# A change to a kernel

A Trainium2 kernel in raw Bass. Each change is traced through the code before it is run; then its result is given, and at the end why.

## The inputs

From the reference program:

~~~python
kernel_name = 'mk_vit_tower_d1_tok_img256_r4_06f017'
~~~

The reference program's inputs, by name, type and shape:

~~~text
x: float32 [32, 3, 64, 64]
L0_tok_W: float32 [64, 768]
L0_tok_b: float32 [64]
L0_attn_ln_g: float32 [64]
L0_attn_ln_b: float32 [64]
L0_attn_w_qkv: float32 [64, 768]
L0_attn_w_out: float32 [256, 64]
L0_attn_b_out: float32 [64]
L0_attn_res_kernel: float32 [8, 1, 33, 1]
L0_ffn_Wg: float32 [64, 8]
L0_ffn_bg: float32 [8]
L0_ffn_W1: float32 [8, 64, 128]
L0_ffn_b1: float32 [8, 128]
L0_ffn_W2: float32 [8, 128, 64]
L0_ffn_b2: float32 [8, 64]
~~~

## The kernel

This version passes the check below. Parts that the changes do not touch are left out, as marked.

~~~python
from contextlib import ExitStack
import numpy as np
import concourse.bass as bass
from concourse import mybir
F32 = mybir.dt.float32
BF16 = mybir.dt.bfloat16
F16 = mybir.dt.float16
ALU = mybir.AluOpType
ACT = mybir.ActivationFunctionType
AX = mybir.AxisListType.X
IMAGES = 32
TOKENS = 16
PADS = 112
ROWS = TOKENS + 1
PER_TILE = 7
TILES = -(-IMAGES // PER_TILE)
D = 64
HEADS = 8
DH = 32
CHUNKS = 6
EXPERTS = 8
HIDDEN = 128
ITERS = 6
EPS = 1e-5
BLOCKS = [min(PER_TILE, IMAGES - PER_TILE * t) for t in range(TILES)]
R = [ROWS * n for n in BLOCKS]
OFF = [ROWS * PER_TILE * t for t in range(TILES)]
RMAX = R[0]
ALL_ROWS = ROWS * IMAGES
C = HEADS * ROWS
WIDE = 128
ALPHA = 3.5
FAR = float(2.0 ** 100)
# ... lines 34 to 36 left out
CST = dict(ident=128, blocks=RMAX, wcol=ROWS, wsym=ROWS, eye=ROWS, selw=PER_TILE, winv=ROWS,
           before=EXPERTS * EXPERTS, farl=RMAX, farr=RMAX)
def starts(widths):
    out, at = {}, 0
    for name, w in widths.items():
        out[name] = (at, at + w)
        at += w
    return out, at
def vit_layer(nc, x_in, p128_in, p65_in, p119_in, b2_in, cst_in, out):
    with ExitStack() as ctx:
        def sb(name, shape, dt=F32):
            return ctx.enter_context(nc.sbuf_tensor(name, shape, dt))
        def sem(name):
            return ctx.enter_context(nc.semaphore(name))
# ... lines 51 to 60 left out
        def v128(name):
            return p128[:, col128[name][0]:col128[name][1]]
        def v65(name, rows=D):
            return p65[0:rows, col65[name][0]:col65[name][1]]
        def v119(name):
            return p119[:, col119[name][0]:col119[name][1]]
        def const(name, rows=128):
            return cst[0:rows, colc[name][0]:colc[name][1]]
        tokw = v128("tokw").rearrange("p (c e) -> p c e", c=CHUNKS)
# ... lines 70 to 75 left out
        toep = v119("toep").rearrange("p (h c) -> p h c", h=HEADS)
        ident = const("ident")
        h = sb("h", [RMAX, TILES, D])
        base = sb("base", [RMAX, TILES, D])
        h2 = sb("h2", [RMAX, TILES, D])
        conv = sb("conv", [RMAX, TILES, D])
        att = sb("att", [RMAX, D])
        resT = sb("resT", [D, ALL_ROWS])
        stats = sb("stats", [RMAX, TILES, 6])
        moments = sb("moments", [RMAX, TILES, 2])
        powarg = sb("powarg", [RMAX, TILES, 2])
        rstd = sb("rstd", [RMAX, TILES, 2])
        exponent = sb("exponent", [RMAX, 2])
        warm = sb("warm", [RMAX, 2])
        xc = sb("xc", [RMAX, TILES, D])
        xnT = sb("xnT", [128, ALL_ROWS])
        qT = sb("qT", [128, 2, 2, RMAX])
        kT = sb("kT", [128, 2, 2, 4, RMAX])
        wvo = sb("wvo", [128, HEADS * D])
        v = sb("v", [RMAX, TILES, HEADS * D])
        score = sb("score", [RMAX, 2, HEADS, ROWS])
        smax = sb("smax", [RMAX, 2, HEADS])
        e = sb("e", [RMAX, 2, HEADS, ROWS])
        z = sb("z", [RMAX, 2, HEADS])
        rz = sb("rz", [RMAX, 2, HEADS])
        a = sb("a", [RMAX, TILES, HEADS, ROWS])
        peaks = sb("peaks", [RMAX, 2, TILES])
        colw = sb("colw", [PER_TILE, TILES, HEADS, ROWS])
        peak = sb("peak", [RMAX, 2])
# ... lines 105 to 107 left out
        rscale = sb("rscale", [RMAX, 1])
        ones2 = sb("ones2", [2, RMAX])
        bd = sb("bd", [RMAX, TILES, 2, HEADS, WIDE], F16)
        bd2 = sb("bd2", [RMAX, TILES, 2, HEADS, WIDE], F16)
        aT = sb("aT", [RMAX, TILES, 2, HEADS, WIDE], F16)
        a16 = sb("a16", [RMAX, TILES, 2, HEADS, ROWS], F16)
        x16 = sb("x16", [RMAX, TILES, 2, HEADS, ROWS], F16)
        x2_16 = sb("x2_16", [RMAX, TILES, 2, HEADS, ROWS], F16)
        w16 = sb("w16", [RMAX, TILES, 2, HEADS, ROWS], F16)
        eye16 = sb("eye16", [RMAX, ROWS], F16)
        blocks16 = sb("blocks16", [RMAX, RMAX], F16)
        ident16 = sb("ident16", [128, 128], F16)
        v3 = sb("v3", [RMAX, TILES, 3, HEADS * D], BF16)
        vrest = sb("vrest", [RMAX, 2, HEADS * D])
        toepbd = sb("toepbd", [RMAX, HEADS, RMAX])
        xm = sb("xm", [RMAX, TILES, HEADS, ROWS])
        xw = sb("xw", [RMAX, TILES, HEADS, ROWS])
        yv3 = sb("yv3", [RMAX, 2, 3, HEADS * D], BF16)
        yvrest = sb("yvrest", [RMAX, 2, HEADS * D])
        farl = sb("farl", [128, RMAX], BF16)
        farr = sb("farr", [128, 4, RMAX], BF16)
        zn = sb("zn", [RMAX, TILES, D])
        zT = sb("zT", [128, TILES, RMAX])
        gate = sb("gate", [RMAX, EXPERTS])
        ahead = sb("ahead", [RMAX, 2, EXPERTS, EXPERTS])
        rank = sb("rank", [RMAX, EXPERTS])
# ... lines 134 to 139 left out
        ps = ctx.enter_context(nc.psum_tensor("ps", [128, 8, 512], F32))
        def bank(b, rows, cols):
            return ps[0:rows, b, 0:cols]
        B_EMB, B_XT, B_QK, B_V = 0, 1, 1, 2
        B_SCORE = 3
        B_GRAM = 5
        B_AT = 6
        B_WVO, B_PEAK, B_TOEP = 3, 0, 1
        def B_ITER(t): return 2 + t
        def B_YV(t): return t % 2
        B_ATT, B_FFN, B_MISC, B_UP, B_PICK = 2, 2, 3, 4, 6
        AT_FFN = 3 * D
# ... lines 152 to 165 left out
        conv_read, base_complete = sem("conv_read"), sem("base_complete")
        setup_done, choose_step = sem("setup_done"), sem("choose_step")
        emb_read, arg_ready, xc_ready = sem("emb_read"), sem("arg_ready"), sem("xc_ready")
        k_ready, score_ready, score_read = sem("k_ready"), sem("score_ready"), sem("score_read")
        a_ready, abd_ready = sem("a_ready"), sem("abd_ready")
        peak_ready, peakd_ready = sem("peak_ready"), sem("peakd_ready")
        ah_ready = sem("ah_ready")
        al_ready = sem("al_ready")
        x_ready, xbd_ready, w_ready, x2l_ready, x2bd_ready = (sem(n) for n in (
            "x_ready", "xbd_ready", "w_ready", "x2l_ready", "x2bd_ready"))
        xh_ready, x2h_ready, wh_ready = sem("xh_ready"), sem("x2h_ready"), sem("wh_ready")
        xl_ready, wl_ready = sem("xl_ready"), sem("wl_ready")
        x2bd_act_ready = sem("x2bd_act_ready")
        v_cut, v_cut_step = sem("v_cut"), sem("v_cut_step")
        yv1_ready, yvrest_ready, yv2_ready, yv3_ready = (sem(n) for n in (
            "yv1_ready", "yvrest_ready", "yv2_ready", "yv3_ready"))
        h2_read, arg2_ready, zn_ready = sem("h2_read"), sem("arg2_ready"), sem("zn_ready")
        gate_read, pick_ready, pickT_ready, hidm_ready, res_ready = (sem(n) for n in (
            "gate_read", "pick_ready", "pickT_ready", "hidm_ready", "res_ready"))
        wvo_ready, xnT_ready, qk_ready, v_ready, e_ready = (sem(n) for n in (
# ... lines 186 to 191 left out
        def x_tile(t, c):
            at = CHUNKS * OFF[t] + c * R[t]
            return x_sb[:, at:at + R[t]]
        def blocks(t, ap):
            return ap[:, :, None, :].broadcast_to([R[t], ap.shape[1], BLOCKS[t], ROWS])
        def mask(t, heads=HEADS):
            m = const("blocks", R[t])[:, 0:R[t]].rearrange("p (g c) -> p g c", c=ROWS)
            return m[:, None, :, :].broadcast_to([R[t], heads, BLOCKS[t], ROWS])
        def spread(engine_tt, dst, src, t, n):
            r = slice(0, R[t])
            shape = [R[t], 2 * HEADS, n, ROWS]
            m = blocks16[r, 0:n * ROWS].rearrange("p (g c) -> p g c", c=ROWS)
            return engine_tt(
                dst[r, t, :, :, 0:n * ROWS].rearrange("p s h (g c) -> p (s h) g c", c=ROWS),
                src[r, t].rearrange("p s h c -> p (s h) c")[:, :, None, :].broadcast_to(shape),
                m[:, None, :, :].broadcast_to(shape), ALU.mult)
        def by_image(ap):
            return ap.rearrange("p h (g c) -> p h g c", c=ROWS)
        ACT_BLOCKS = 2
        block = ctx.enter_context(nc.Block())
        fills = [("exponent", exponent[:], -0.5), ("xnT", xnT[:], 0.0), ("p65", p65[D:, :], 0.0),
                 ("wvo", wvo[D:, :], 0.0), ("kT", kT[:], 0.0),
                 ("peaks", peaks[:], 0.0), ("ones2", ones2[:], 1.0),
                 ("b2", b2[:], 0.0), ("pickT", pickT[:], 0.0),
                 ("pickTb", pickTb[:], 0.0),
                 ("bd", bd[:, 0:TILES - 1, :, :, RMAX:], 0.0), ("bd", bd[:, TILES - 1, :, :, R[-1]:], 0.0),
                 ("aT", aT[:, 0:TILES - 1, :, :, RMAX:], 0.0), ("aT", aT[:, TILES - 1, :, :, R[-1]:], 0.0),
                 ("v", v[64:RMAX, TILES - 1, :], 0.0), ("base", base[64:RMAX, TILES - 1, :], 0.0),
                 ("bd2", bd2[:, 0:TILES - 1, :, :, RMAX:], 0.0), ("bd2", bd2[:, TILES - 1, :, :, R[-1]:], 0.0),
                 ("zT", zT[D:, :, :], 0.0), ("zT", zT[D:D + 1, :, :], 1.0)]
        def filled(name):
            return max(n + 1 for n, fill in enumerate(fills) if fill[0] == name)
        @block.sync
        def _(sp):
            sp.dma_start(p128[:, 0:CHUNKS * D], p128_in[:, 0:CHUNKS * D]).then_inc(tokw_loaded, 16)
            for t in range(TILES):
                cols = slice(CHUNKS * OFF[t], CHUNKS * (OFF[t] + R[t]))
                sp.dma_start(x_sb[:, cols], x_in[:, cols]).then_inc(x_in_sem[t], 16)
            sp.wait_ge(pool_setup, filled("p65"))
            bias_row = slice(col65["wg"][0], n65)
            sp.dma_start(p65[D:D + 1, bias_row], p65_in[D:D + 1, bias_row]).then_inc(bias_loaded, 16)
            sp.wait_ge(pool_setup, filled("b2"))
            sp.dma_start(b2[0:EXPERTS, :], b2_in).then_inc(bias_loaded, 16)
            for t in range(TILES):
                sp.wait_ge(res_ready, t + 1)
                cols = slice(OFF[t], OFF[t] + R[t])
                sp.dma_start(out[:, cols], resT[:, cols]).then_inc(stored, 16)
            sp.wait_ge(stored, 16 * TILES)
        @block.gpsimd
        def _(pool):
            def fill(n):
                if n:
                    pool.wait_ge(pool_setup, n)
                nc.gpsimd.memset(fills[n][1], fills[n][2]).then_inc(pool_setup, 1)
            def rstd_of(t):
                r = slice(0, R[t])
                pool.wait_ge(arg_ready, 2 * (t + 1))
                nc.gpsimd.tensor_tensor(rstd[r, t, :], powarg[r, t, :], exponent[r, :],
                                        ALU.pow).then_inc(rstd_ready, 1)
# ... lines 251 to 253 left out
            def base_of(t):
                r = slice(0, R[t])
                if t == 0:
                    pool.wait_ge(p119_loaded, 16)
                pool.wait_ge(xc_ready, 2 * (t + 1))
                nc.gpsimd.tensor_tensor(base[r, t, :], h[r, t, :], v119("bout")[r, :],
                                        ALU.add).then_inc(base_step, 1)
                pool.wait_ge(base_step, t + 1)
                nc.gpsimd.tensor_tensor(base[r, t, :], base[r, t, :], h2[r, t, :],
                                        ALU.add).then_inc(base_ready, 1)
            def cut_v(t):
                r = slice(0, R[t])
                pool.wait_ge(v_ready, t + 1)
                nc.gpsimd.tensor_copy(v3[r, t, 0], v[r, t]).then_inc(v_cut_step, 1)
                pool.wait_ge(v_cut_step, 3 * t + 1)
                nc.gpsimd.tensor_tensor(vrest[r, t % 2], v[r, t], v3[r, t, 0], ALU.subtract).then_inc(v_cut_step, 1)
                pool.wait_ge(v_cut_step, 3 * t + 2)
                nc.gpsimd.tensor_copy(v3[r, t, 1], vrest[r, t % 2]).then_inc(v_cut_step, 1)
                pool.wait_ge(v_cut_step, 3 * t + 3)
                nc.gpsimd.tensor_tensor(v3[r, t, 2], vrest[r, t % 2], v3[r, t, 1], ALU.subtract).then_inc(v_cut, 1)
            pool.wait_ge(pool_setup, first)
            rstd_of(0)
            for s in range(TILES + 1):
                if s + 1 < TILES:
                    rstd_of(s + 1)
                if s == 0:
                    for n in range(first, len(fills)):
                        fill(n)
                    pool.wait_ge(pool_setup, len(fills))
                if s >= 1:
                    cut_v(s - 1)
            for t in range(TILES):
                base_of(t)
            def second_x(t, count):
                pool.wait_ge(xh_ready, count)
                nc.gpsimd.tensor_tensor(x16[0:R[t], t, 1], xm[0:R[t], t], x16[0:R[t], t, 0], ALU.subtract
                                        ).then_inc(xl_ready, 1)
            for t in range(TILES):
                second_x(t, t + 1)
            with pool.Fori(0, ITERS) as it:
                for t in range(TILES):
                    pool.wait_ge(wh_ready, it * TILES + (t + 1))
                    nc.gpsimd.tensor_tensor(w16[0:R[t], t, 1], xw[0:R[t], t], w16[0:R[t], t, 0], ALU.subtract
                                            ).then_inc(wl_ready, 1)
                for t in range(TILES):
                    second_x(t, it * TILES + (TILES + t + 1))
            pool.wait_ge(conv_read, 1)
            pool.wait_ge(base_ready, TILES)
            nc.gpsimd.tensor_tensor(base[:, :, :], base[:, :, :], conv[:, :, :], ALU.add).then_inc(base_complete, 1)
            def third_yv(t):
                r, p = slice(0, R[t]), t % 2
                pool.wait_ge(yv2_ready, t + 1)
                nc.gpsimd.tensor_tensor(yv3[r, p, 2], yvrest[r, p], yv3[r, p, 1], ALU.subtract
                                        ).then_inc(yv3_ready, 1)
            third_yv(0)
            third_yv(1)
            for t in range(TILES):
                r = slice(0, R[t])
                pool.wait_ge(arg2_ready, t + 1)
                nc.gpsimd.tensor_tensor(rstd[r, t, 0:1], powarg[r, t, 0:1], exponent[r, 0:1],
                                        ALU.pow).then_inc(rstd2_ready, 1)
                if t + 2 < TILES:
                    third_yv(t + 2)
        @block.scalar
        def _(act):
# ... lines 319 to 330 left out
            def turned(t):
                if t == 0:
                    act.wait_ge(p65_loaded, 16)
                    act.wait_ge(pool_setup, filled("xnT"))
                act.wait_ge(xt_done, t + 1)
                cols = slice(OFF[t], OFF[t] + R[t])
                nc.scalar.activation(
                    xnT[0:D, cols].rearrange("p (n s) -> p n s", s=ROWS)[:, :, 1:ROWS],
                    bank(B_XT, D, R[t]).rearrange("p (n s) -> p n s", s=ROWS)[:, :, 1:ROWS],
                    ACT.Identity, bias=ln[:, 1:2], scale=ln[:, 0:1]).then_inc(xnT_ready, 1)
            def q_k_out(t):
                p = t % 2
                if t == 0:
                    act.wait_ge(pool_setup, filled("kT"))
                    act.wait_ge(wvo_done, 1)
                    nc.scalar.copy(wvo[0:D, :], bank(B_WVO, D, HEADS * D)).then_inc(wvo_ready, 1)
                act.wait_ge(qk_done, t + 1)
                if t >= 2:
# ... lines 349 to 357 left out
            def v_out(t):
                r = slice(0, R[t])
                act.wait_ge(v_done, t + 1)
                nc.scalar.copy(v[r, t, :], bank(B_V, R[t], HEADS * D)).then_inc(v_ready, 1)
            def softmax_exp(t):
                act.wait_ge(score_ready, t + 1)
                nc.scalar.activation(e[0:R[t], t % 2], score[0:R[t], t % 2], ACT.Exp).then_inc(e_ready, 1)
            def first_a(t):
                act.wait_ge(a_ready, 2 * t + 1)
                nc.scalar.copy(a16[0:R[t], t, 0], a[0:R[t], t]).then_inc(ah_ready, 1)
            def gram_out(t):
                act.wait_ge(gram_done, t + 1)
                nc.scalar.copy(colw[0:BLOCKS[t], t], bank(B_GRAM, BLOCKS[t], C).rearrange(
                    "p (h c) -> p h c", c=ROWS)).then_inc(cols_ready, 1)
                nc.scalar.copy(xm[0:R[t], t], ps[0:R[t], B_GRAM, C:2 * C].rearrange(
                    "p (h c) -> p h c", c=ROWS)).then_inc(gram_read, 1)
            def turned_a(t, part):
                if t == 0 and part == 0:
                    act.wait_ge(pool_setup, filled("aT"))
                act.wait_ge(at_done, 2 * t + part + 1)
                nc.scalar.copy(aT[0:R[t], t, part, :, 0:R[t]],
                               ps[0:R[t], B_AT + part, :].bitcast(F16).rearrange("p (h n) -> p h n", h=HEADS)[:, :, 0:R[t]]
                               ).then_inc(at_ready, 1)
# ... lines 381 to 393 left out
                if s >= 2:
                    turned_a(s - 2, 1)
                if s < TILES:
                    v_out(s)
            act.wait_ge(toep_done, 1)
            nc.scalar.copy(conv[:, :, :], bank(B_TOEP, RMAX, TILES * D).rearrange("p (t d) -> p t d", t=TILES)
                           ).then_inc(conv_read, 1)
            def spread_last(dst, src, t):
                r = slice(0, R[t])
                for g in range(BLOCKS[t] - ACT_BLOCKS, BLOCKS[t]):
                    last = nc.scalar.activation(
                        dst[r, t, :, :, ROWS * g:ROWS * g + ROWS].rearrange("p s h c -> p (s h) c"),
                        src[r, t].rearrange("p s h c -> p (s h) c"), ACT.Copy,
                        scale=const("blocks", R[t])[:, ROWS * g:ROWS * g + 1])
                return last
            def first_x(t, count):
                act.wait_ge(x_ready, count)
                nc.scalar.copy(x16[0:R[t], t, 0], xm[0:R[t], t]).then_inc(xh_ready, 1)
            def spread_x(t, count):
                act.wait_ge(xl_ready, count)
                spread_last(bd, x16, t).then_inc(xbd_act_ready, 1)
            def first_x2_w(t, count):
                r = slice(0, R[t])
                act.wait_ge(w_ready, count)
                nc.scalar.activation(x2_16[r, t, 0], ps[r, B_ITER(t), 0:C].rearrange("p (h c) -> p h c", c=ROWS),
                                     ACT.Copy, scale=-1.0 / 7.0).then_inc(x2h_ready, 1)
                nc.scalar.copy(w16[r, t, 0], xw[r, t]).then_inc(wh_ready, 1)
            def spread_x2(t, count):
                act.wait_ge(x2l_ready, count)
                spread_last(bd2, x2_16, t).then_inc(x2bd_act_ready, 1)
            for t in range(TILES):
                first_x(t, t + 1)
                if t >= 1:
                    spread_x(t - 1, t)
            with act.Fori(0, ITERS) as it:
                for t in range(TILES):
                    first_x2_w(t, it * TILES + (t + 1))
                    if t == 0:
                        spread_x(TILES - 1, it * TILES + TILES)
                    else:
                        spread_x2(t - 1, it * TILES + t)
                for t in range(TILES):
                    first_x(t, it * TILES + (TILES + t + 1))
                    if t == 0:
                        spread_x2(TILES - 1, it * TILES + TILES)
                    else:
                        spread_x(t - 1, it * TILES + (TILES + t))
            spread_x(TILES - 1, (ITERS + 1) * TILES)
            def first_yv(t):
                act.wait_ge(yv_done, t + 1)
                if t >= 2:
                    act.wait_ge(att_done, t - 1)
                nc.scalar.activation(yv3[0:R[t], t % 2, 0], bank(B_YV(t), R[t], HEADS * D), ACT.Copy,
                                     scale=1.0 / ALPHA).then_inc(yv1_ready, 1)
            def second_yv(t):
                act.wait_ge(yvrest_ready, t + 1)
                nc.scalar.copy(yv3[0:R[t], t % 2, 1], yvrest[0:R[t], t % 2]).then_inc(yv2_ready, 1)
            def gelu(t, half):
                act.wait_ge(up_done, 2 * t + half + 1)
                if t >= 2 and half == 0:
                    act.wait_ge(hidm_ready, 2 * (t - 1))
                nc.scalar.activation(hid[:, t % 2, 4 * half:4 * half + 4, 0:R[t]],
                                     bank(B_UP + half, HIDDEN, 4 * R[t]).rearrange("p (e n) -> p e n", e=4),
                                     ACT.Gelu).then_inc(hid_ready, 1)
            def pick_out(t):
                p = t % 2
                act.wait_ge(pickT_done, t + 1)
                if t >= 2:
                    act.wait_ge(ffn_done, t - 1)
                src = bank(B_MISC, EXPERTS, R[t])
                nc.scalar.copy(pickTb[0:EXPERTS, p, 0:R[t]], src).then_inc(pickT_ready, 1)
                nc.scalar.copy(pickT[0:EXPERTS, p, 0:R[t]], src).then_inc(pickT_ready, 1)
            def z_out(t):
                act.wait_ge(zt_done, t + 1)
                nc.scalar.copy(zT[0:D, t, 0:R[t]], bank(B_MISC, D, R[t])).then_inc(zT_ready, 1)
            def result(t):
                act.wait_ge(ffn_done, t + 1)
                nc.scalar.copy(resT[:, OFF[t]:OFF[t] + R[t]], ps[0:D, B_FFN, AT_FFN:AT_FFN + R[t]]).then_inc(res_ready, 1)
            for t in range(2):
                first_yv(t)
# ... lines 474 to 489 left out
        def _(dve):
            steps = [0]
            def own(instruction):
                steps[0] += 1
                instruction.then_inc(dve_step, 1)
                dve.wait_ge(dve_step, steps[0])
            tt, ts, stt = nc.vector.tensor_tensor, nc.vector.tensor_scalar, nc.vector.scalar_tensor_tensor
            def layernorm_stats(t, src):
                r = slice(0, R[t])
                own(nc.vector.bn_stats(stats[r, t, :], src))
                own(nc.vector.bn_aggr(moments[r, t, :], stats[r, t, :]))
            def masks():
                dve.wait_ge(cst_loaded, 16)
                nc.vector.tensor_copy(farl[:, :], const("farl")).then_inc(setup_done, 1)
                nc.vector.tensor_copy(farr[:, :, :], const("farr")[:, None, :].broadcast_to([128, 4, RMAX])
                                      ).then_inc(setup_done, 1)
                nc.vector.tensor_copy(blocks16[:, :], const("blocks", RMAX)).then_inc(setup_done, 1)
                nc.vector.tensor_copy(ident16[:, :], ident).then_inc(setup_done, 1)
            def other_constants():
                nc.vector.tensor_copy(onehot[:, :, :],
                                      ident[:, 0:EXPERTS][:, :, None].broadcast_to([128, EXPERTS, HIDDEN])).then_inc(setup_done, 1)
                nc.vector.tensor_copy(eye16[:, :], const("eye", RMAX)).then_inc(setup_done, 1)
                dve.wait_ge(p119_loaded, 16)
                tt(by_image(toepbd[:, :, :]), blocks(0, toep), mask(0), ALU.mult).then_inc(setup_done, 1)
            def embed(t):
                r = slice(0, R[t])
                if t == 0:
                    dve.wait_ge(tokb_loaded, 16)
                dve.wait_ge(emb_done, t + 1)
                tt(h[r, t, :], bank(B_EMB, R[t], D), v119("tokb")[r, :], ALU.add).then_inc(emb_read, 1)
                dve.wait_ge(emb_read, t + 1)
                layernorm_stats(t, h[r, t, :])
                ts(powarg[r, t, 0:1], moments[r, t, 1:2], EPS, None, ALU.add).then_inc(arg_ready, 1)
                ts(powarg[r, t, 1:2], moments[r, t, 1:2], 1.0 + EPS, EPS * EPS, ALU.mult, ALU.add
                   ).then_inc(arg_ready, 1)
            def normalise(t):
                r = slice(0, R[t])
                dve.wait_ge(rstd_ready, t + 1)
                ts(xc[r, t, :], h[r, t, :], moments[r, t, 0:1], rstd[r, t, 1:2], ALU.subtract, ALU.mult
                   ).then_inc(xc_ready, 1)
                ts(h2[r, t, :], h[r, t, :], moments[r, t, 0:1], rstd[r, t, 0:1], ALU.subtract, ALU.mult
                   ).then_inc(xc_ready, 1)
            def scores_out(t):
# ... lines 533 to 536 left out
                for c in range(2):
                    dve.wait_ge(score_done, 2 * t + c + 1)
                    nc.vector.tensor_reduce(
                        score[r, p, 4 * c:4 * c + 4, :],
                        bank(B_SCORE + c, R[t], 4 * R[t]).rearrange("p (h g c) -> p h c g", h=4, c=ROWS),
                        AX, ALU.max).then_inc(score_read, 1)
                dve.wait_ge(score_read, 2 * (t + 1))
                own(nc.vector.tensor_reduce(smax[r, p, :], score[r, p], AX, ALU.max))
                tt(score[r, p], score[r, p], smax[r, p, :, None].broadcast_to([R[t], HEADS, ROWS]),
                   ALU.subtract).then_inc(score_ready, 1)
            def softmax(t):
                r = slice(0, R[t])
# ... lines 549 to 555 left out
                own(tt(e[r, p], e[r, p], rz[r, p, :, None].broadcast_to([R[t], HEADS, ROWS]), ALU.mult))
                tt(a[r, t], e[r, p], wsym, ALU.mult).then_inc(a_ready, 1)
                own(nc.vector.tensor_reduce(z[r, p, :], e[r, p], AX, ALU.add))
                nc.vector.tensor_reduce(peaks[r, 0, t:t + 1], z[r, p, :], AX, ALU.max).then_inc(a_ready, 1)
            def spread_a(t):
                r = slice(0, R[t])
                if t == 0:
                    dve.wait_ge(setup_done, 4)
                dve.wait_ge(ah_ready, t + 1)
                tt(a16[r, t, 1], a[r, t], a16[r, t, 0], ALU.subtract).then_inc(al_ready, 1)
                dve.wait_ge(al_ready, t + 1)
                spread(tt, bd, a16, t, BLOCKS[t]).then_inc(abd_ready, 1)
            embed(0)
            masks()
            normalise(0)
            for s in range(TILES + 2):
# ... lines 572 to 581 left out
                if 1 <= s <= TILES:
                    if s == 1:
                        dve.wait_ge(pool_setup, filled("peaks"))
                    softmax(s - 1)
            def column_peaks(tiles, rows):
                n = len(tiles)
                t0 = tiles[0]
                own(tt(colw[0:rows, t0:t0 + n].rearrange("p t h c -> p (t h) c"),
                       colw[0:rows, t0:t0 + n].rearrange("p t h c -> p (t h) c"),
                       const("winv", rows)[:, None, :].broadcast_to([rows, n * HEADS, ROWS]), ALU.mult))
                own(nc.vector.tensor_reduce(peaks[0:rows, 1, t0:t0 + n],
                                            colw[0:rows, t0:t0 + n].rearrange("p t h c -> p t (h c)"),
                                            AX, ALU.max))
            dve.wait_ge(cols_ready, TILES - 1)
            dve.wait_ge(a_ready, 2 * TILES)
            column_peaks(range(TILES - 1), PER_TILE)
            dve.wait_ge(cols_ready, TILES)
            column_peaks([TILES - 1], BLOCKS[-1])
            nc.vector.tensor_reduce(peak[:, :], peaks[:, :, :], AX, ALU.max).then_inc(peak_ready, 1)
            dve.wait_ge(peakT_done, 1)
            own(nc.vector.tensor_reduce(peak2[:, :], bank(B_PEAK, 2, RMAX), AX, ALU.max))
            ts(peakd[:, :], ident[0:2, 0:2], peak2[:, 0:1], None, ALU.mult).then_inc(peakd_ready, 1)
            dve.wait_ge(peakb_done, 1)
            own(nc.vector.tensor_reduce(scale[:, :], bank(B_PEAK, RMAX, 2), AX, ALU.mult))
            own(nc.vector.reciprocal(rscale[:, :], scale[:, :]))
            def new_x(t, count):
                r = slice(0, R[t])
                prod = ps[r, B_ITER(t), C:2 * C].rearrange("p (h c) -> p h c", c=ROWS)
                dve.wait_ge(prod_done, count)
                stt(xm[r, t], xm[r, t], 13.0 / 4.0, prod, ALU.mult, ALU.add).then_inc(x_ready, 1)
            def spread_x(t, count):
                dve.wait_ge(xl_ready, count)
                spread(tt, bd, x16, t, BLOCKS[t] - ACT_BLOCKS).then_inc(xbd_ready, 1)
            def new_w(t, count):
                r = slice(0, R[t])
                dve.wait_ge(x2_done, count)
                stt(xw[r, t], ps[r, B_ITER(t), 0:C].rearrange("p (h c) -> p h c", c=ROWS), 2.0 / 49.0, xm[r, t],
                    ALU.mult, ALU.subtract).then_inc(w_ready, 1)
            def second_x2(t, count):
                r = slice(0, R[t])
                dve.wait_ge(x2h_ready, count)
                stt(x2_16[r, t, 1], ps[r, B_ITER(t), 0:C].rearrange("p (h c) -> p h c", c=ROWS), -1.0 / 7.0,
                    x2_16[r, t, 0], ALU.mult, ALU.subtract).then_inc(x2l_ready, 1)
            def spread_x2(t, count):
                dve.wait_ge(x2l_ready, count)
                spread(tt, bd2, x2_16, t, BLOCKS[t] - ACT_BLOCKS).then_inc(x2bd_ready, 1)
            dve.wait_ge(gram_read, TILES)
            dve.wait_ge(at_done, 2 * TILES)
            for t in range(TILES):
                r = slice(0, R[t])
                ts(xm[r, t], xm[r, t], rscale[r, 0:1], ALPHA, ALU.mult, ALU.mult).then_inc(x_ready, 1)
                if t >= 1:
                    spread_x(t - 1, t)
            with dve.Fori(0, ITERS) as it:
                for t in range(TILES):
                    new_w(t, it * TILES + (t + 1))
                    if t == 0:
                        spread_x(TILES - 1, it * TILES + TILES)
                    else:
                        second_x2(t - 1, it * TILES + t)
                        spread_x2(t - 1, it * TILES + t)
                for t in range(TILES):
                    if t == 0:
                        second_x2(TILES - 1, it * TILES + TILES)
                    new_x(t, it * TILES + (t + 1))
                    if t == 0:
                        spread_x2(TILES - 1, it * TILES + TILES)
                    else:
                        spread_x(t - 1, it * TILES + (TILES + t))
            spread_x(TILES - 1, (ITERS + 1) * TILES)
            def rest_of_yv(t):
                r = slice(0, R[t])
                p = t % 2
                dve.wait_ge(yv1_ready, t + 1)
                if t >= 2:
                    dve.wait_ge(yv3_ready, t - 1)
                stt(yvrest[r, p], bank(B_YV(t), R[t], HEADS * D), 1.0 / ALPHA, yv3[r, p, 0], ALU.mult, ALU.subtract
                    ).then_inc(yvrest_ready, 1)
            def attention_out(t):
                r = slice(0, R[t])
                dve.wait_ge(att_done, t + 1)
                nc.vector.tensor_reduce(att[r], bank(B_ATT, R[t], 3 * D).rearrange("p (j d) -> p d j", j=3),
                                        AX, ALU.add).then_inc(h2_read, 1)
                dve.wait_ge(h2_read, t + 1)
                if t == 0:
                    dve.wait_ge(base_complete, 1)
                own(tt(h2[r, t, :], base[r, t, :], att[r], ALU.add))
                layernorm_stats(t, h2[r, t, :])
                ts(powarg[r, t, 0:1], moments[r, t, 1:2], EPS, None, ALU.add).then_inc(arg2_ready, 1)
            def normalise_h2(t):
                r = slice(0, R[t])
                dve.wait_ge(rstd2_ready, t + 1)
                ts(zn[r, t, :], h2[r, t, :], moments[r, t, 0:1], rstd[r, t, 0:1], ALU.subtract, ALU.mult
                   ).then_inc(zn_ready, 1)
            def choose(t):
                r = slice(0, R[t])
                shape = [R[t], EXPERTS, EXPERTS]
                dve.wait_ge(gate_done, t + 1)
                nc.vector.tensor_copy(gate[r, :], bank(B_MISC, R[t], EXPERTS)).then_inc(gate_read, 1)
                dve.wait_ge(gate_read, t + 1)
                other = gate[r, None, :].broadcast_to(shape)
                mine = gate[r, :, None].broadcast_to(shape)
                tied = ahead[r, 1]
                tt(ahead[r, 0], other, mine, ALU.is_gt).then_inc(choose_step, 1)
                own(tt(tied, other, mine, ALU.is_equal))
                own(tt(tied, tied, const("before", R[t]).rearrange("p (e j) -> p e j", e=EXPERTS), ALU.mult))
                dve.wait_ge(choose_step, t + 1)
                own(nc.vector.tensor_reduce(rank[r, :], ahead[r].rearrange("p k e j -> p e k j"),
                                            mybir.AxisListType.XY, ALU.add))
                ts(pick[r, t, :], rank[r, :], 2.0, None, ALU.is_lt).then_inc(pick_ready, 1)
            def pick_hidden(t, half):
                p = t % 2
                dve.wait_ge(pickb_done, 2 * t + half + 1)
                dve.wait_ge(hid_ready, 2 * t + half + 1)
                if t >= 2:
                    dve.wait_ge(ffn_done, t - 1)
                tt(hidm[:, p, 4 * half:4 * half + 4, 0:R[t]], hid[:, p, 4 * half:4 * half + 4, 0:R[t]],
                   bank(B_PICK + half, HIDDEN, 4 * R[t]).rearrange("p (e n) -> p e n", e=4), ALU.mult
                   ).then_inc(hidm_ready, 1)
# ... lines 701 to 707 left out
                    normalise_h2(s - 1)
                if s >= 2:
                    pick_hidden(s - 2, 0)
                    pick_hidden(s - 2, 1)
                if s + 1 < TILES:
                    rest_of_yv(s + 1)
        @block.tensor
        def _(pe):
            mm = nc.tensor.matmul
            def parts_product(out, stationary, moving, more=()):
                steps = [(stationary[:, i], moving[:, j]) for i in range(stationary.shape[1])
                         for j in range(moving.shape[1])] + list(more)
                for i, (lhsT, rhs) in enumerate(steps):
                    last = mm(out, lhsT, rhs, start=(i == 0), stop=(i == len(steps) - 1))
                return last
            def w_v_w_out():
                pe.wait_ge(wv_loaded, 16)
                for c in range(2):
                    last = mm(ps[0:D, B_WVO, c * 4 * D:(c + 1) * 4 * D], wvT[:, c, :], woutbd[:, c, :],
                              start=True, stop=True)
                last.then_inc(wvo_done, 1)
            def embed(t):
                pe.wait_ge(x_in_sem[t], 16)
                if t == 0:
                    pe.wait_ge(tokw_loaded, 16)
                if t >= 1:
                    pe.wait_ge(emb_read, t)
                for c in range(CHUNKS):
                    last = mm(bank(B_EMB, R[t], D), x_tile(t, c), tokw[:, c, :],
                              start=(c == 0), stop=(c == CHUNKS - 1))
                last.then_inc(emb_done, 1)
            def turn(t):
                pe.wait_ge(xc_ready, 2 * t + 1)
                if t == 0:
                    pe.wait_ge(cst_loaded, 16)
                if t >= 1:
                    pe.wait_ge(qk_ready, 5 * t)
                nc.tensor.transpose(bank(B_XT, D, R[t]), xc[0:R[t], t, :], ident[0:R[t], 0:R[t]]
                                    ).then_inc(xt_done, 1)
# ... lines 747 to 761 left out
            def scores(t):
                p = t % 2
                pe.wait_ge(qk_ready, 5 * (t + 1))
                if t == 0:
                    pe.wait_ge(setup_done, 2)
                for c in range(2):
                    if t >= 1:
# ... lines 769 to 774 left out
            def gram(t):
                r = slice(0, R[t])
                pe.wait_ge(a_ready, 2 * t + 1)
                if t == 0:
                    pe.wait_ge(pool_setup, filled("bd"))
                if t >= 1:
                    pe.wait_ge(gram_read, t)
                mm(bank(B_GRAM, BLOCKS[t], C), const("selw", R[t])[:, 0:BLOCKS[t]],
                   a[r, t].rearrange("p h c -> p (h c)"), start=True, stop=True)
                pe.wait_ge(abd_ready, t + 1)
                for k in range(HEADS):
                    last = parts_product(ps[:, B_GRAM, C + k * ROWS:C + (k + 1) * ROWS], bd[r, t, :, k],
                                         a16[r, t, :, k])
                last.then_inc(gram_done, 1)
            def turn_a(t):
                r = slice(0, R[t])
                for part in range(2):
                    if t >= 1:
                        pe.wait_ge(at_ready, 2 * (t - 1) + part + 1)
                    out16 = ps[:, B_AT + part, :].bitcast(F16).rearrange("p (h n) -> p h n", h=HEADS)
                    for k in range(HEADS):
                        last = nc.tensor.transpose(out16[:, k, 0:R[t]], bd[r, t, part, k, :], ident16[r, r])
                    last.then_inc(at_done, 1)
            def convolution():
                pe.wait_ge(setup_done, 7)
                pe.wait_ge(v_ready, TILES)
                pe.wait_ge(qk_ready, 5 * TILES)
                for k in range(HEADS):
                    last = mm(bank(B_TOEP, RMAX, TILES * D).rearrange("p (t d) -> p t d", t=TILES),
                              toepbd[:, k, :], v[:, :, k * D:(k + 1) * D], start=(k == 0), stop=(k == HEADS - 1))
                last.then_inc(toep_done, 1)
            embed(0)
            for s in range(TILES + 2):
                if s < TILES:
# ... lines 809 to 823 left out
            pe.wait_ge(peakd_ready, 1)
            mm(bank(B_PEAK, RMAX, 2), ones2[:, :], peakd[:, :], start=True, stop=True).then_inc(peakb_done, 1)
            pe.wait_ge(at_ready, 2 * TILES)
            pe.wait_ge(pool_setup, filled("bd2"))
            with pe.Fori(0, ITERS) as it:
                for t in range(TILES):
                    r = slice(0, R[t])
                    pe.wait_ge(xbd_ready, it * TILES + (t + 1))
                    pe.wait_ge(xbd_act_ready, it * TILES + (t + 1))
                    for k in range(HEADS):
                        last = parts_product(ps[:, B_ITER(t), k * ROWS:(k + 1) * ROWS],
                                             bd[r, t, :, k], x16[r, t, :, k])
                    last.then_inc(x2_done, 1)
                for t in range(TILES):
                    r = slice(0, R[t])
                    pe.wait_ge(wl_ready, it * TILES + (t + 1))
                    pe.wait_ge(x2bd_ready, it * TILES + (t + 1))
                    pe.wait_ge(x2bd_act_ready, it * TILES + (t + 1))
                    for k in range(HEADS):
                        last = parts_product(ps[:, B_ITER(t), C + k * ROWS:C + (k + 1) * ROWS],
                                             bd2[r, t, :, k], w16[r, t, :, k],
                                             [(bd2[r, t, i, k], eye16[r, :]) for i in range(2)])
                    last.then_inc(prod_done, 1)
            def x_times_v(t):
                r = slice(0, R[t])
                pe.wait_ge(xbd_ready, TILES * ITERS + t + 1)
                pe.wait_ge(xbd_act_ready, TILES * ITERS + t + 1)
                pe.wait_ge(v_cut, t + 1)
                if t >= 2:
                    pe.wait_ge(yvrest_ready, t - 1)
                if t == 1:
                    pe.wait_ge(conv_read, 1)
                for k in range(HEADS):
                    last = parts_product(ps[:, B_YV(t), k * D:(k + 1) * D], bd[r, t, :, k],
                                         v3[r, t, :, k * D:(k + 1) * D])
                last.then_inc(yv_done, 1)
            def a_times(t):
                r = slice(0, R[t])
                pe.wait_ge(yv3_ready, t + 1)
                if t >= 1:
                    pe.wait_ge(h2_read, t)
                if t >= 2:
                    pe.wait_ge(res_ready, t - 1)
                steps = [(k, i) for k in range(HEADS) for i in range(2)]
                for n, (k, i) in enumerate(steps):
                    last = mm(bank(B_ATT, 128, 3 * D).rearrange("p (j d) -> p j d", j=3), aT[r, t, i, k],
                              yv3[r, t % 2, :, k * D:(k + 1) * D], start=(n == 0), stop=(n == len(steps) - 1))
                last.then_inc(att_done, 1)
            def turn_z(t):
                pe.wait_ge(zn_ready, t + 1)
                if t >= 1:
                    pe.wait_ge(pickT_ready, 2 * t)
                nc.tensor.transpose(bank(B_MISC, D, R[t]), zn[0:R[t], t, :], ident[0:R[t], 0:R[t]]
                                    ).then_inc(zt_done, 1)
            def gates(t):
                if t == 0:
                    pe.wait_ge(bias_loaded, 32)
                    pe.wait_ge(ffn_loaded, 32)
                    pe.wait_ge(pool_setup, filled("zT"))
                pe.wait_ge(zT_ready, t + 1)
                mm(bank(B_MISC, R[t], EXPERTS), zT[:, t, 0:R[t]], wg, start=True, stop=True
                   ).then_inc(gate_done, 1)
            def up(t, half):
                if t >= 1:
                    pe.wait_ge(hid_ready, 2 * (t - 1) + half + 1)
                for k in range(4):
                    last = mm(ps[:, B_UP + half, k * R[t]:(k + 1) * R[t]], w1[:, 4 * half + k, :],
                              zT[:, t, 0:R[t]], start=True, stop=True)
                last.then_inc(up_done, 1)
            def turn_picks(t):
                pe.wait_ge(pick_ready, t + 1)
                nc.tensor.transpose(bank(B_MISC, EXPERTS, R[t]), pick[0:R[t], t, :], ident[0:R[t], 0:R[t]]
                                    ).then_inc(pickT_done, 1)
            def picks(t):
                pe.wait_ge(pickT_ready, 2 * t + 1)
                for half in range(2):
                    if t >= 1:
                        pe.wait_ge(hidm_ready, 2 * (t - 1) + half + 1)
                    for k in range(4):
                        last = mm(ps[:, B_PICK + half, k * R[t]:(k + 1) * R[t]], onehot[:, 4 * half + k, :],
                                  pickTb[:, t % 2, 0:R[t]], start=True, stop=True)
                    last.then_inc(pickb_done, 1)
            def down(t):
                out = ps[0:D, B_FFN, AT_FFN:AT_FFN + R[t]]
                pe.wait_ge(h2_read, min(t + 2, TILES))
                mm(out, h2[0:R[t], t, :], ident[0:R[t], 0:R[t]], start=True, stop=False)
                pe.wait_ge(pickT_ready, 2 * t + 2)
                mm(out, b2[:, :], pickT[:, t % 2, 0:R[t]], start=False, stop=False)
                for k in range(EXPERTS):
                    if k % 4 == 0:
                        pe.wait_ge(hidm_ready, 2 * t + k // 4 + 1)
                    last = mm(out, w2[:, k, :], hidm[:, t % 2, k, 0:R[t]], start=False, stop=(k == EXPERTS - 1))
                last.then_inc(ffn_done, 1)
# ... lines 917 to 963 left out
def pack(rows, widths, parts):
    cols, n = starts(widths)
    out = np.zeros((rows, n), np.float32)
    for name, (lo, hi) in cols.items():
        out[:len(parts[name]), lo:hi] = parts[name]
    return out
def kernel(x, L0_tok_W, L0_tok_b, L0_attn_ln_g, L0_attn_ln_b, L0_attn_w_qkv, L0_attn_w_out, L0_attn_b_out,
# ... lines 971 to 1004 left out
    args = [nc.dram_tensor(f"{n}_dram", a.shape, F32, kind="ExternalInput").ap() for n, a in arrays.items()]
    out = nc.dram_tensor("out_dram", [D, ALL_ROWS], F32, kind="ExternalOutput").ap()
# ... lines 1007 to 1011 left out
~~~

## The check

Each version is built for the chip and then run in the instruction-level simulator with its race detector on. The run must end, and the outputs must be finite and agree with the reference within bounds. A version can fail by a data race, a semaphore race, a deadlock, NaN or inf, wrong values, a read of memory that it has not written, or a refusal by the build. The simulator fills memory that was never written with NaN and refuses most reads of bytes that still belong to an earlier tile.

## Change 1, to the kernel above

~~~diff
--- before.py
+++ after.py
@@ -114,13 +114,13 @@
         x16 = sb("x16", [RMAX, TILES, 2, HEADS, ROWS], F16)
         x2_16 = sb("x2_16", [RMAX, TILES, 2, HEADS, ROWS], F16)
         w16 = sb("w16", [RMAX, TILES, 2, HEADS, ROWS], F16)
-        eye16 = sb("eye16", [RMAX, ROWS], F16)
         blocks16 = sb("blocks16", [RMAX, RMAX], F16)
         ident16 = sb("ident16", [128, 128], F16)
         v3 = sb("v3", [RMAX, TILES, 3, HEADS * D], BF16)
         vrest = sb("vrest", [RMAX, 2, HEADS * D])
         toepbd = sb("toepbd", [RMAX, HEADS, RMAX])
         xm = sb("xm", [RMAX, TILES, HEADS, ROWS])
+        xe = sb("xe", [RMAX, TILES, HEADS, ROWS])
         xw = sb("xw", [RMAX, TILES, HEADS, ROWS])
         yv3 = sb("yv3", [RMAX, 2, 3, HEADS * D], BF16)
         yvrest = sb("yvrest", [RMAX, 2, HEADS * D])
@@ -173,7 +173,8 @@
         al_ready = sem("al_ready")
         x_ready, xbd_ready, w_ready, x2l_ready, x2bd_ready = (sem(n) for n in (
             "x_ready", "xbd_ready", "w_ready", "x2l_ready", "x2bd_ready"))
-        xh_ready, x2h_ready, wh_ready = sem("xh_ready"), sem("x2h_ready"), sem("wh_ready")
+        xh_ready, x2h_ready = sem("xh_ready"), sem("x2h_ready")
+        xe_ready, wh_ready = sem("xe_ready"), sem("wh_ready")
         xl_ready, wl_ready = sem("xl_ready"), sem("wl_ready")
         x2bd_act_ready = sem("x2bd_act_ready")
         v_cut, v_cut_step = sem("v_cut"), sem("v_cut_step")
@@ -207,7 +208,7 @@
                 m[:, None, :, :].broadcast_to(shape), ALU.mult)
         def by_image(ap):
             return ap.rearrange("p h (g c) -> p h g c", c=ROWS)
-        ACT_BLOCKS = 2
+        ACT_BLOCKS = [2] * (TILES - 1) + [1]
         block = ctx.enter_context(nc.Block())
         fills = [("exponent", exponent[:], -0.5), ("xnT", xnT[:], 0.0), ("p65", p65[D:, :], 0.0),
                  ("wvo", wvo[D:, :], 0.0), ("kT", kT[:], 0.0),
@@ -288,15 +289,23 @@
                 pool.wait_ge(xh_ready, count)
                 nc.gpsimd.tensor_tensor(x16[0:R[t], t, 1], xm[0:R[t], t], x16[0:R[t], t, 0], ALU.subtract
                                         ).then_inc(xl_ready, 1)
+            def less_eye(t):
+                eye = const("eye", R[t])[:, None, :].broadcast_to([R[t], HEADS, ROWS])
+                nc.gpsimd.tensor_tensor(xe[0:R[t], t], xm[0:R[t], t], eye, ALU.subtract).then_inc(xe_ready, 1)
             for t in range(TILES):
                 second_x(t, t + 1)
+                less_eye(t)
             with pool.Fori(0, ITERS) as it:
                 for t in range(TILES):
+                    pool.wait_ge(w_ready, it * TILES + (t + 1))
+                    nc.gpsimd.tensor_tensor(w16[0:R[t], t, 0], xw[0:R[t], t], xw[0:R[t], t], ALU.max
+                                            ).then_inc(wh_ready, 1)
                     pool.wait_ge(wh_ready, it * TILES + (t + 1))
                     nc.gpsimd.tensor_tensor(w16[0:R[t], t, 1], xw[0:R[t], t], w16[0:R[t], t, 0], ALU.subtract
                                             ).then_inc(wl_ready, 1)
                 for t in range(TILES):
                     second_x(t, it * TILES + (TILES + t + 1))
+                    less_eye(t)
             pool.wait_ge(conv_read, 1)
             pool.wait_ge(base_ready, TILES)
             nc.gpsimd.tensor_tensor(base[:, :, :], base[:, :, :], conv[:, :, :], ALU.add).then_inc(base_complete, 1)
@@ -400,7 +409,7 @@
                            ).then_inc(conv_read, 1)
             def spread_last(dst, src, t):
                 r = slice(0, R[t])
-                for g in range(BLOCKS[t] - ACT_BLOCKS, BLOCKS[t]):
+                for g in range(BLOCKS[t] - ACT_BLOCKS[t], BLOCKS[t]):
                     last = nc.scalar.activation(
                         dst[r, t, :, :, ROWS * g:ROWS * g + ROWS].rearrange("p s h c -> p (s h) c"),
                         src[r, t].rearrange("p s h c -> p (s h) c"), ACT.Copy,
@@ -412,12 +421,11 @@
             def spread_x(t, count):
                 act.wait_ge(xl_ready, count)
                 spread_last(bd, x16, t).then_inc(xbd_act_ready, 1)
-            def first_x2_w(t, count):
+            def first_x2(t, count):
                 r = slice(0, R[t])
                 act.wait_ge(w_ready, count)
                 nc.scalar.activation(x2_16[r, t, 0], ps[r, B_ITER(t), 0:C].rearrange("p (h c) -> p h c", c=ROWS),
                                      ACT.Copy, scale=-1.0 / 7.0).then_inc(x2h_ready, 1)
-                nc.scalar.copy(w16[r, t, 0], xw[r, t]).then_inc(wh_ready, 1)
             def spread_x2(t, count):
                 act.wait_ge(x2l_ready, count)
                 spread_last(bd2, x2_16, t).then_inc(x2bd_act_ready, 1)
@@ -427,7 +435,7 @@
                     spread_x(t - 1, t)
             with act.Fori(0, ITERS) as it:
                 for t in range(TILES):
-                    first_x2_w(t, it * TILES + (t + 1))
+                    first_x2(t, it * TILES + (t + 1))
                     if t == 0:
                         spread_x(TILES - 1, it * TILES + TILES)
                     else:
@@ -508,7 +516,6 @@
             def other_constants():
                 nc.vector.tensor_copy(onehot[:, :, :],
                                       ident[:, 0:EXPERTS][:, :, None].broadcast_to([128, EXPERTS, HIDDEN])).then_inc(setup_done, 1)
-                nc.vector.tensor_copy(eye16[:, :], const("eye", RMAX)).then_inc(setup_done, 1)
                 dve.wait_ge(p119_loaded, 16)
                 tt(by_image(toepbd[:, :, :]), blocks(0, toep), mask(0), ALU.mult).then_inc(setup_done, 1)
             def embed(t):
@@ -611,11 +618,12 @@
                 stt(xm[r, t], xm[r, t], 13.0 / 4.0, prod, ALU.mult, ALU.add).then_inc(x_ready, 1)
             def spread_x(t, count):
                 dve.wait_ge(xl_ready, count)
-                spread(tt, bd, x16, t, BLOCKS[t] - ACT_BLOCKS).then_inc(xbd_ready, 1)
+                spread(tt, bd, x16, t, BLOCKS[t] - ACT_BLOCKS[t]).then_inc(xbd_ready, 1)
             def new_w(t, count):
                 r = slice(0, R[t])
                 dve.wait_ge(x2_done, count)
-                stt(xw[r, t], ps[r, B_ITER(t), 0:C].rearrange("p (h c) -> p h c", c=ROWS), 2.0 / 49.0, xm[r, t],
+                dve.wait_ge(xe_ready, count)
+                stt(xw[r, t], ps[r, B_ITER(t), 0:C].rearrange("p (h c) -> p h c", c=ROWS), 2.0 / 49.0, xe[r, t],
                     ALU.mult, ALU.subtract).then_inc(w_ready, 1)
             def second_x2(t, count):
                 r = slice(0, R[t])
@@ -624,7 +632,7 @@
                     x2_16[r, t, 0], ALU.mult, ALU.subtract).then_inc(x2l_ready, 1)
             def spread_x2(t, count):
                 dve.wait_ge(x2l_ready, count)
-                spread(tt, bd2, x2_16, t, BLOCKS[t] - ACT_BLOCKS).then_inc(x2bd_ready, 1)
+                spread(tt, bd2, x2_16, t, BLOCKS[t] - ACT_BLOCKS[t]).then_inc(x2bd_ready, 1)
             dve.wait_ge(gram_read, TILES)
             dve.wait_ge(at_done, 2 * TILES)
             for t in range(TILES):
@@ -634,11 +642,12 @@
                     spread_x(t - 1, t)
             with dve.Fori(0, ITERS) as it:
                 for t in range(TILES):
+                    if t >= 1:
+                        second_x2(t - 1, it * TILES + t)
                     new_w(t, it * TILES + (t + 1))
                     if t == 0:
                         spread_x(TILES - 1, it * TILES + TILES)
                     else:
-                        second_x2(t - 1, it * TILES + t)
                         spread_x2(t - 1, it * TILES + t)
                 for t in range(TILES):
                     if t == 0:
@@ -714,9 +723,9 @@
         @block.tensor
         def _(pe):
             mm = nc.tensor.matmul
-            def parts_product(out, stationary, moving, more=()):
+            def parts_product(out, stationary, moving):
                 steps = [(stationary[:, i], moving[:, j]) for i in range(stationary.shape[1])
-                         for j in range(moving.shape[1])] + list(more)
+                         for j in range(moving.shape[1])]
                 for i, (lhsT, rhs) in enumerate(steps):
                     last = mm(out, lhsT, rhs, start=(i == 0), stop=(i == len(steps) - 1))
                 return last
@@ -796,7 +805,7 @@
                         last = nc.tensor.transpose(out16[:, k, 0:R[t]], bd[r, t, part, k, :], ident16[r, r])
                     last.then_inc(at_done, 1)
             def convolution():
-                pe.wait_ge(setup_done, 7)
+                pe.wait_ge(setup_done, 6)
                 pe.wait_ge(v_ready, TILES)
                 pe.wait_ge(qk_ready, 5 * TILES)
                 for k in range(HEADS):
@@ -841,8 +850,7 @@
                     pe.wait_ge(x2bd_act_ready, it * TILES + (t + 1))
                     for k in range(HEADS):
                         last = parts_product(ps[:, B_ITER(t), C + k * ROWS:C + (k + 1) * ROWS],
-                                             bd2[r, t, :, k], w16[r, t, :, k],
-                                             [(bd2[r, t, i, k], eye16[r, :]) for i in range(2)])
+                                             bd2[r, t, :, k], w16[r, t, :, k])
                     last.then_inc(prod_done, 1)
             def x_times_v(t):
                 r = slice(0, R[t])
~~~

### Trace

1. Hunks in order.
- `eye16` (SBUF, F16) goes; `xe` [119, 5, 8, 17] F32 comes.
- Semaphore `xe_ready` is added.
- `ACT_BLOCKS` becomes [2, 2, 2, 2, 1].
- Pool: `less_eye(t)` writes `xe`. `w16[.., 0]` is now written on Pool by `ALU.max`, incrementing `wh_ready`.
- ACT: `first_x2` no longer copies `xw`; `spread_last` indexes the list.
- DVE: the `eye16` copy goes; `new_w` waits on `xe_ready` and reads `xe`; `second_x2(t - 1)` moves ahead of `new_w(t)`; both spreads index the list.
- PE: `more` goes from `parts_product`; the `setup_done` wait goes 7 to 6; the product loses its two eye matmuls.

2. Sizes: 32 images, 7 per tile, so TILES = 5 and BLOCKS = 7, 7, 7, 7, 4. R = 119 four times, then 68. C = 136.

3. Is the algebra kept? Before, xw = 2/49·x2 − x and prod = bd2ᵀ·w + bd2ᵀ·eye. Now xe = x − eye, and xw = 2/49·x2 − x + eye. The product with `bd2` is linear in its moving operand, so both forms give bd2ᵀ·(w + eye). `const("eye", R[t])` is [R, 17], broadcast over heads, where the old matmul used the same `eye16[r, :]` for each k. Signs agree.

4. Is precision lost? The coefficients fix the value of eye: with ALPHA 3.5, a quartic step with terms 13/4, −15/4, 7/4, −1/4 needs 3.5·15/4 = 13.125 = 1.75·c, so c = 7.5, exact in F16. `w16` now carries 7.5 on its diagonal, in high and low F16 parts of about 22 bits, an error near 2e-6. It is multiplied by x2, so small components receive a proportionally small error. `parts_product` still takes all 2×2 part pairs. No material loss is visible. The max of `xw` with itself is `xw`, and the low part is taken from the actually rounded high part.

5. Is each new Pool operand legal? `xm`, `xw`, `xe`, `w16` and `cst` are all SBUF; none is PSUM, which GPSIMD cannot reach according to the Trainium skill's GPSIMD page. An F16 output from F32 inputs is the form that `second_x` has. The zero step lies in a free dimension, and dim 0 stays the partitions. The max is elementwise, with equal shapes.

6. Does Pool read `cst` before it lands? First `less_eye(0)` follows `second_x(0, 1)`, which waits `xh_ready` 1. ACT raises that after `x_ready` 1, and DVE raises that after its `dve.wait_ge(cst_loaded, 16)` in `masks()`. The chain orders the load.

7. First reads of `xe`: Pool raises `xe_ready` to 5 before its loop. `new_w(t)` in trip 0 waits t+1, in trip 3 it waits 15+t+1, in trip 5 it waits 25+t+1. `less_eye` gives 5 + 5·it increments before trip it, so tile t's value of trip it is increment 5·it+t+1. Only Pool increments it, always in tile order. Final value 35; the last five have no waiter and need none.

8. Can `less_eye` of trip it overwrite `xe[t]` while `new_w(t)` reads it? Its preceding wait is `xh_ready` ≥ 5·it+5+t+1, hence `x_ready` from `new_x(t)`, hence `prod_done`, hence `wl_ready`, which Pool raised after `w_ready` from that `new_w(t)`. Closed. In the other direction, `new_x(t)` rewrites `xm[t]` while Pool may be reading it: DVE has already passed `dve.wait_ge(xe_ready, count)` for the same t. Closed.

9. Pool neighbours. The high part writes `w16[.., 0]` and the next op reads it; `pool.wait_ge(wh_ready, it * TILES + (t + 1))` stands between, which the GPSIMD page calls for when core shares may matter. `second_x` and `less_eye` write different buffers and only share the read of `xm`. PE waits only `wl_ready`, but Pool waited for the high part before issuing the low one, so both are complete.

10. Overwrites of `w16` and `xw` in the next trip: `w_ready` for tile t there follows `x2_done`, which follows the new spread of x, which follows `new_x(t)` and its `prod_done`. PE's reads of `w16[t]` are finished by then, and so are Pool's reads of `xw[t]`, through `wl_ready`. ACT no longer reads `xw`.

11. PSUM. ACT lost an op whose semaphore helped PE; is its bank read still ordered? `first_x2(t)` reads bank 2+t after `w_ready`; then `x2h_ready`, DVE `second_x2(t)`, `x2l_ready`, `x2bd_ready`, and PE waits `x2bd_ready` before writing columns C:2C of that bank. ACT and DVE never read one bank together: `new_w(t)` ends before `first_x2(t)` starts, which ends before `second_x2(t)`. The moved pair touches banks 2+t−1 and 2+t. The PSUM page's bank rule is kept.

12. Deadlock from the reorder? Trip 0, DVE: new_w(0) gives w_ready 1; spread_x(4) waits `xl_ready` 5 from Pool's preamble; second_x2(0) waits `x2h_ready` 1. ACT: first_x2(0) gives it without needing new_w(1), then its spread_x(4), then first_x2(1) waits w_ready 2. DVE issues new_w(1), and spread_x2(0) finds x2l_ready 1. The middle and last tiles repeat this. After t = 4, DVE's second_x2(4) waits x2h_ready 5, which ACT gives after new_w(4). Pool serves w_ready 1..5, then second_x(0) waits xh_ready 6, from new_x(0), which needs only wl_ready 1 and the x2 spreads. Trip 1's new_w(0) waits xe_ready 6, which comes directly after second_x(0, 6). No cycle. Neither `w_ready` nor `wh_ready` has a second incrementing engine.

13. Does the split still cover everything? Tile 4: DVE takes 4−1 = 3 blocks, columns 0:51; ACT takes g = 3, columns 51:68; the fill covers 68:128. Tiles 0–3: 0:85 by DVE, 85:119 by ACT, 119:128 filled. For both `bd` and `bd2` no overlap and no gap. PE waits both engines' counts.

14. `setup_done`: four in `masks`, then onehot and toepbd, total 6. `pe.wait_ge(setup_done, 6)` still includes toepbd. The printed waits 2 and 4 lie inside `masks`.

15. Matmul groups: the product goes from 6 to 4 steps, with start at 0 and stop at 3, each head's group ending before the next start in the bank. No printed caller passes `more`.

16. Space: `xe` costs 5·8·17·4 = 2720 bytes per partition, `eye16` returned 34. The total cannot be formed, since several allocations are left out, though the printed ones make the kernel large. This stays as residual risk, as does one extra semaphore. Left-out lines in project, softmax and the rest are not judged.

17. Weighing: no fault is found. The riskiest new access is DVE's read of `xe` against Pool's write across engines and trips, closed by `dve.wait_ge(xe_ready, count)` on one side and the `xh_ready` wait in `second_x` on the other. The forecast is a pass, with small doubt over SBUF space.

Verdict before the run: it passes the check (chance of passing: 88 in 100).

### Result

The version was refused by the build.

~~~text
AssertionError: tensor_tensor on nc.gpsimd: max with in0 dt.float32, in1 dt.float32 and out dt.float16 has no Pool-engine datapath: with a floating-point out the Pool engine runs only pow, or add, subtract and mult on floating-point inputs (neuron-cc: NCC_IBIR766 "the Pool engine only supports pow/add/subtract/mult for float TensorTensor", or NCC_IXCG966 / NCC_IXCG083 when in0 is a 32- or 64-bit integer); use nc.vector.tensor_tensor
  line 1015, in kernel: vit_layer(nc, *args, out)
  line 241, in vit_layer: @block.gpsimd
  line 301, in _: nc.gpsimd.tensor_tensor(w16[0:R[t], t, 0], xw[0:R[t], t], xw[0:R[t], t], ALU.max
~~~

## Trying a fix

The message names a `tensor_tensor` on `nc.gpsimd` with `max`, in0 and in1 float32 and out float16. With a floating-point out, the Pool engine runs only `pow`, or add, subtract and mult on floating-point inputs. Line 301 is the high-part write of `w16[0:R[t], t, 0]`, which the change moved from ACT to Pool and wrote as the `ALU.max` of `xw` with itself. Step 5 judged its memories and shapes, not its operation. The repair has to supply the rounded high part on Pool and keep the `wh_ready` increment. `nc.gpsimd.tensor_copy` does so, as `cut_v` does from F32 to BF16. Moving the write to `nc.vector` would undo the placement. The other printed Pool `tensor_tensor` calls, `less_eye` included, use `pow`, add or subtract.

~~~diff
--- before.py
+++ after.py
@@ -299,6 +299,5 @@
                 for t in range(TILES):
                     pool.wait_ge(w_ready, it * TILES + (t + 1))
-                    nc.gpsimd.tensor_tensor(w16[0:R[t], t, 0], xw[0:R[t], t], xw[0:R[t], t], ALU.max
-                                            ).then_inc(wh_ready, 1)
+                    nc.gpsimd.tensor_copy(w16[0:R[t], t, 0], xw[0:R[t], t]).then_inc(wh_ready, 1)
                     pool.wait_ge(wh_ready, it * TILES + (t + 1))
                     nc.gpsimd.tensor_tensor(w16[0:R[t], t, 1], xw[0:R[t], t], w16[0:R[t], t, 0], ALU.subtract
~~~

The copy has no ALU operation for the build to refuse and writes the same F16 rounding of `xw`. Its place, its wait on `w_ready` and its single `wh_ready` increment stay, so every count stands. The build reached line 301 after the printed `sb` and semaphore allocations, so `xe` and `xe_ready` fit. What remains is a later refusal or a race that the first message hid; the waits on `xe_ready` and `xh_ready` appear to close the new orderings. Chance of passing: 90 in 100.

The patched version passed the check.

The run confirms that `nc.gpsimd.tensor_copy` from F32 to F16 builds and that the whole version, with `xe` and the new counts, passes; it was not run on a chip. The patch cures the fault for the check. It adds no wait and gives up no part of the change, since both halves of `w16` are still cut on Pool. The printed code shows no other place to mend.

## Why change 1 failed

The message itself supplies the rule that decides the case: with a floating-point output, the allowed Pool `tensor_tensor` operations are a short list, whatever the memories and shapes. Before the change the rule did not apply, because ACT made the cut with `nc.scalar.copy(w16[r, t, 0], xw[r, t])`, which is no `tensor_tensor` at all. The build stops while the Pool block is traced, so no wait or count of the change had been tested.

On a chip. The build refuses this version, so no program exists and nothing reaches a chip.

The trace in hindsight. Step 5 went wrong. It asked whether each new Pool operand is legal and checked memory space, dtypes and steps, then closed with "The max is elementwise, with equal shapes". That the engine has this max for float tensors was assumed. The printed code gave a hint: its other Pool `tensor_tensor` ops are only pow, add and subtract, and a max of `xw` with itself is an odd way to write a copy, while `cut_v` cuts its first part with `nc.gpsimd.tensor_copy`. The comparison with `second_x` said nothing of the operation, and its dtypes did not match either: `second_x` subtracts the F16 `x16[0:R[t], t, 0]`, so only one of its inputs is F32. Step 17's "no fault is found" rests on step 5 and falls with it.

The counts for `xe_ready`, `setup_done` and the block split hold on recount, and the patched version, which keeps them, passed.

To carry over. When a change adds a GPSIMD `tensor_tensor` or moves work onto that engine, check the ALU operation itself against what Pool supports for the output dtype: by this message, a float output allows only pow, or add, subtract and mult on floating-point inputs. Legal memory, dtypes and shapes do not settle it.
